# A change to a kernel

A Trainium2 kernel in Tile. Each change is traced through the code before it is run; then its result is given, and at the end why.

## The inputs

The reference program's inputs, by name, type and shape:

~~~text
x: float32 [8, 256, 256]
ctx_768: float32 [8, 256, 192]
mask_BxS2_bk0: bool [8, 256]
L0_attn_wq: float32 [16, 256, 16]
L0_attn_bq: float32 [16, 1, 16]
L0_attn_wk: float32 [16, 256, 16]
L0_attn_bk: float32 [16, 1, 16]
L0_attn_wv: float32 [16, 256, 16]
L0_attn_bv: float32 [16, 1, 16]
L0_attn_wo: float32 [256, 256]
L0_attn_bo: float32 [256]
L0_xattn_Wq: float32 [256, 256]
L0_xattn_bq: float32 [256]
L0_xattn_Wk: float32 [192, 256]
L0_xattn_bk: float32 [256]
L0_xattn_Wv: float32 [192, 256]
L0_xattn_bv: float32 [256]
L0_ffn_gate_w: float32 [256, 8]
L0_ffn_Wg: float32 [8, 256, 512]
L0_ffn_Wu: float32 [8, 256, 512]
L0_ffn_Wd: float32 [8, 512, 256]
L1_attn_Wq: float32 [256, 256]
L1_attn_bq: float32 [256]
L1_attn_Wk: float32 [256, 256]
L1_attn_bk: float32 [256]
L1_attn_Wv: float32 [256, 256]
L1_attn_bv: float32 [256]
L1_attn_Wo: float32 [256, 256]
L1_attn_bo: float32 [256]
L1_xattn_ln_x_g: float32 [192]
L1_xattn_ln_x_b: float32 [192]
L1_xattn_ln_l_g: float32 [256]
L1_xattn_ln_l_b: float32 [256]
L1_xattn_qn_g: float32 [64]
L1_xattn_kn_g: float32 [64]
L1_xattn_Wq: float32 [256, 256]
L1_xattn_Wkv: float32 [512, 192]
L1_xattn_Wlkv: float32 [512, 256]
L1_xattn_Wo: float32 [256, 256]
L1_xattn_bo: float32 [256]
L1_ffn_Wr: float32 [256, 8]
L1_ffn_W1: float32 [8, 256, 1024]
L1_ffn_b1: float32 [8, 1024]
L1_ffn_W2: float32 [8, 1024, 256]
L1_ffn_b2: float32 [8, 256]
L2_attn_w_qkv: float32 [256, 768]
L2_attn_w_out: float32 [256, 256]
L2_xattn_Wq: float32 [256, 512]
L2_xattn_Wk: float32 [192, 512]
L2_xattn_Wv: float32 [192, 512]
L2_xattn_Wo: float32 [512, 256]
L2_xattn_bo: float32 [256]
L2_ffn_Ws1: float32 [256, 128]
L2_ffn_Ws2: float32 [128, 256]
L2_ffn_W1: float32 [8, 256, 128]
L2_ffn_W2: float32 [8, 128, 256]
L2_ffn_Wr: float32 [256, 8]
L3_attn_Wq: float32 [256, 1024]
L3_attn_Wk: float32 [256, 1024]
L3_attn_Wv: float32 [256, 1024]
L3_attn_Wo: float32 [1024, 256]
L3_attn_rel_emb: float32 [32, 16]
L3_xattn_Wq: float32 [256, 1024]
L3_xattn_Wk: float32 [192, 1024]
L3_xattn_Wv: float32 [192, 1024]
L3_xattn_Wo: float32 [1024, 256]
L3_xattn_bo: float32 [256]
L3_ffn_shared_w1: float32 [1024, 256]
L3_ffn_shared_w2: float32 [256, 1024]
L3_ffn_experts_w1: float32 [8, 1024, 256]
L3_ffn_experts_w2: float32 [8, 256, 1024]
L3_ffn_gate_w: float32 [8, 256]
~~~

## The kernel

This version passes the check below. Parts that the changes do not touch are left out, as marked.

~~~python
from contextlib import ExitStack, contextmanager
import numpy as np
import concourse.bass as bass
import concourse.tile as tile
from concourse.ap import dram_disjoint_views
from concourse import mybir
from concourse.masks import make_identity
from concourse._compat import with_exitstack
F32 = mybir.dt.float32
I32 = mybir.dt.int32
U8 = mybir.dt.uint8
AF = mybir.ActivationFunctionType
# ... lines 13 to 15 left out
P = 128
B, S, D, C = 8, 256, 256, 192
NT = S // P
# ... lines 19 to 25 left out
def decoder_kernel(ctx: ExitStack, tc: tile.TileContext, t: dict, out: bass.AP, run=range(12)):
    nc = tc.nc
    const = ctx.enter_context(tc.tile_pool(name="const", bufs=1))
    xpool = ctx.enter_context(tc.tile_pool(name="xpool", bufs=1))
    xtpool = ctx.enter_context(tc.tile_pool(name="xtpool", bufs=6))
    ring = ctx.enter_context(tc.tile_pool(name="ring", bufs=6))
    small = ctx.enter_context(tc.tile_pool(name="small", bufs=4))
    rows = ctx.enter_context(tc.tile_pool(name="rows", bufs=4))
    dram = ctx.enter_context(tc.tile_pool(name="dram", bufs=1, space=bass.MemoryType.DRAM))
    ps = ctx.enter_context(tc.tile_pool(name="ps", bufs=2, space=PSUM))
# ... lines 36 to 41 left out
    def bank(tag, name):
        tag = by_layer[1].get(tag, tag)
        pool = ps if tag in ("mm", "av") else by_layer[0]
        return pool.tile([P, 512], F32, tag=tag, name=name)
# ... lines 46 to 60 left out
    slots = dram.tile([E8 * B * S, D], F32, tag="slots", name="slots")
# ... lines 62 to 78 left out
        xb = xpool.tile([P, NT, D], F32, tag=f"x{b}", name=f"x{b}")
# ... lines 80 to 84 left out
        return ring.tile([P, 2048], F32, tag="w", name=name)
    def wload(dst, src):
        nc.sync.dma_start(out=dst, in_=src)
    def wpart(w, c0, k, cols, src):
        p = src.shape[0] // k
        v = w[:p, c0:c0 + k * cols].rearrange("p (k c) -> p k c", k=k)
        wload(v, src.rearrange("(k p) c -> p k c", p=p))
# ... lines 92 to 94 left out
    def in_order(ins):
        ins = ins.ins
        if ins.engine in chains:
            if chains[ins.engine] is not None:
# ... lines 99 to 112 left out
    def matmul(*args, **kw):
        in_order(nc.tensor.matmul(*args, **kw))
    def transpose(*args):
        in_order(nc.tensor.transpose(*args))
    def evac(dst, src):
        turn[0] += 1
        if turn[0] % 3 == 0:
            nc.scalar.copy(dst, src)
        else:
            dve.tensor_copy(dst, src)
    def leave(dst, src):
        if mybir.EngineType.DVE in chains:
            nc.scalar.copy(dst, src)
        else:
            evac(dst, src)
    def rstd_of(srcs, name):
        n = len(srcs)
        st = small.tile([P, n, 6], F32, tag="st", name=f"st_{name}")
        mv = small.tile([P, n, 2], F32, tag="mv", name=f"mv_{name}")
        for i, s in enumerate(srcs):
# ... lines 133 to 139 left out
    def transpose_x(b, name):
        p, off = b // 2, (b % 2) * S
        if b % 2 == 0:
            xT_next[p] = xtpool.tile([P, 2, 2 * S], F32, tag="xT", name=f"xT{p}_{name}")
        tr = bank("tr", f"xtr_{name}_{b}")
        for c in range(2):
            for q in range(NT):
                transpose(tr[:, c * S + q * P:c * S + (q + 1) * P],
                                    xs[b][:, q, c * P:(c + 1) * P], ident)
        dst, src = xT_next[p][:, :, off:off + S], tr.rearrange("p (c s) -> p c s", c=2)
        if name == "l4":
            for c in range(2):
                nc.scalar.activation(dst[:, c, :], src[:, c, :], AF.Copy,
                                     accum_out=sums5[:, c, b:b + 1])
        else:
            leave(dst, src)
    def norm_stats(b, y, name):
        return (b, y) + rstd_of([y[:, q, :] for q in range(NT)], f"{name}_{b}")
    def norm_scaled(of):
        b, y, mv, rs = of
        for q in range(NT):
            dve.tensor_scalar(xs[b][:, q, :], y[:, q, :], mv[:, q, 0:1], rs[:, q:q + 1],
                                    ALU.subtract, ALU.mult)
    def norm(b, y, name):
        norm_scaled(norm_stats(b, y, name))
    def finish(b, name, last):
        if last:
            nc.sync.dma_start(out=out[b].rearrange("(t p) d -> p t d", p=P), in_=xs[b])
        else:
            transpose_x(b, name)
    def norm_and_transpose(b, y, name, last):
        norm(b, y, name)
        finish(b, name, last)
    def xTb(b):
        return [xT[b // 2][:, c, (b % 2) * S:(b % 2) * S + S] for c in range(2)]
    def proj_T(w, srcs, col0, name):
        pt = bank("mm", name)
        for c in range(2):
            for k, s in enumerate(srcs):
                matmul(pt[:, c * S:(c + 1) * S],
# ... lines 180 to 188 stand in the diff
                                 start=(k == 0), stop=(k == len(srcs) - 1))
        return pt
    def exp_scores(wk, sc, segs, sums, s0, name):
        n = segs[-1][2]
        nm = small.tile([P, 2], F32, tag="nm", name=f"nm_{name}")
        if len(segs) == 2 and segs[0][2] - segs[0][1] == segs[1][2] - segs[1][1]:
            dve.tensor_reduce(nm, sc[:, :n].rearrange("p (a k) -> p a k", a=2), AX.X,
                                    ALU.max, negate=True)
        else:
            for i, (q, lo, hi) in enumerate(segs):
                dve.tensor_reduce(nm[:, i:i + 1], sc[:, lo:hi], AX.X, ALU.max, negate=True)
        ex = wk.tile([P, 512], F32, tag="ex", name=f"ex_{name}", bufs=3)
        for i, (q, lo, hi) in enumerate(segs):
            nc.scalar.activation(ex[:, lo:hi], sc[:, lo:hi], AF.Exp, bias=nm[:, i:i + 1],
                                 accum_out=sums[:, q, s0:s0 + 1])
        return ex
    def keys_first(wk, ex, n, name):
        tr = bank("tr", f"etr_{name}")
        for lo in range(0, n, P):
            transpose(tr[:, lo:lo + P], ex[:, lo:lo + P], ident)
        eT = wk.tile([P, 512], F32, tag="eT", name=f"eT_{name}", bufs=3)
        evac(eT[:, :n], tr[:, :n])
        return eT
    def softmax_av(wk, sc, segs, v, vcol, d, av, acol, sums, s0, name):
        n = segs[-1][2]
        ex = exp_scores(wk, sc, segs, sums, s0, name)
        eT = keys_first(wk, ex, n, name)
        for q, lo, hi in segs:
            nk = (hi - lo) // P
            for k in range(nk):
                matmul(av[:, q * 256 + acol:q * 256 + acol + d],
                                 eT[:, lo + k * P:lo + (k + 1) * P], v[:, k, vcol:vcol + d],
                                 start=(k == 0), stop=(k == nk - 1))
    def normalized(wk, av, sums, nh, d, name):
        rc = small.tile([P, NT, nh], F32, tag="rc", name=f"rc_{name}")
        dve.reciprocal(rc, sums)
        at = wk.tile([P, NT, 256], F32, tag="at", name=f"at_{name}", bufs=2)
# ... lines 226 to 230 left out
    def transposed(wk, at, name, aT_bufs=6):
        tr = bank("tr", f"atr_{name}")
# ... lines 233 to 237 left out
        evac(aT, tr.rearrange("p (c s) -> p c s", c=2))
        return aT
    def project_out_mm(aTs, wo, name):
        po = bank("mm", f"po_{name}")
# ... lines 242 to 247 left out
    def add_x(wk, b, po, bo, name):
        if bo is not None:
            xb = wk.tile([P, NT, D], F32, tag="xb", name=f"xb_{name}", bufs=2)
# ... lines 251 to 259 left out
    def attention16(li, kind, wq, wk_, wv, wo, tabs=None, kbias=None, bv=None, bo=None, last=False):
# ... lines 261 to 264 left out
        with tc.tile_pool(name=f"wk{li}", bufs=2) as wk:
# ... lines 266 to 280 left out
            def masked(dst, src, i):
                scale = hc[:, 4 + i % 2:5 + i % 2] if i < 2 else hc[:, i % 2:i % 2 + 1]
                if tabs is not None:
                    dve.scalar_tensor_tensor(dst, src, scale, tabs[:, i], ALU.mult, ALU.add)
                elif kbias is not None:
                    for c in range(2):
                        nc.scalar.activation(dst[:, c, :], src[:, c, :], AF.Identity, scale=scale,
                                             bias=kbias[:, 2 * i + c:2 * i + c + 1])
                elif i < 2:
                    nc.scalar.activation(dst, src, AF.Copy, scale=scale)
                else:
                    nc.scalar.activation(dst, src, AF.Identity, scale=scale, bias=hc[:, i:i + 1])
            def project_qk(b, k):
                pt = proj_T(wk_ if k else wq, xTb(b), 0, f"p{'qk'[k]}_{li}_{b}")
                return pt.rearrange("p (c s) -> p c s", c=2)
            def leave_qk(b, k, pt):
                for i in (2 * k, 2 * k + 1):
                    tg = wk.tile([P, 2, S], F32, tag=f"qk{i}", name=f"qk{i}_{li}_{b}")
                    masked(tg, pt, i)
                    qk[b, i] = tg
            def leave_v(b, pv):
                vp = vpads[b % 2]
                for e in range(2):
                    dst = vp[:, :, e::2, 16 * e:16 * e + 16]
                    pve = pv.rearrange("p (q h e) -> p q h e", q=NT, e=d)[:, :, e::2, :]
                    for q in range(NT):
                        if bv is not None:
                            dve.tensor_tensor(
                                dst[:, q], pve[:, q],
                                bv.rearrange("p (h e) -> p h e", e=d)[:, e::2, :], ALU.add)
                        else:
                            nc.scalar.copy(dst[:, q], pve[:, q])
            def project_v(b):
                leave_v(b, proj_tok(wv, xTb(b), 0, f"pv_{li}_{b}"))
            def step(i, s, first=lambda: None):
# ... lines 316 to 340 left out
                first()
# ... lines 342 to 367 left out
            def turn_maxima(i):
                b, c = blocks[i]
                tr = bank("mm", f"ntr_{li}_{b}_{c}")
# ... lines 371 to 379 left out
            def attend(i, e, whats):
                b, c = blocks[i]
                if (e, whats[0]) == (0, 0):
                    avs[i] = bank("av", f"av_{li}_{b}_{c}")
                av, vp = avs[i], vpads[b % 2]
                for what in whats:
                    for k in range(2):
                        for j in range(4):
                            h, r = 8 * c + 2 * j + e, 32 * j
                            q0 = P if causal and k == 1 else 0
                            first = e == 0 and what == 0 and k == 0
                            matmul(av[r:r + 32, what * S + q0:(what + 1) * S],
                                   vp[:, k, h, :] if what == 0 else ones[:, e, :],
                                   eTs[i, e, j // 2][:, j % 2, k * S:k * S + S - q0],
                                   start=first, stop=e == 1 and what == 1 and k == 1,
                                   skip_group_check=True)
# ... lines 396 to 406 left out
            with order_of_text(mybir.EngineType.PE, mybir.EngineType.DVE):
# ... lines 408 to 415 left out
                for i, (b, c) in enumerate(blocks):
                    more = b + 1 < B
                    if c == 0:
                        step(i, 0, lambda: normalise(i - 1, 0))
                        normalise(i - 1, 1)
                        if more:
                            pk = project_qk(b + 1, 1)
                        step(i, 1)
                        if more:
                            leave_qk(b + 1, 1, pk)
                            pq = project_qk(b + 1, 0)
                    else:
                        step(i, 0)
                        if b > 0:
                            norm_scaled(ys.pop(b - 1))
# ... lines 431 to 433 left out
                        if more:
                            pv = proj_tok(wv, xTb(b + 1), 0, f"pv_{li}_{b + 1}")
                    step(i, 2)
                    if more:
                        if c == 0:
                            leave_qk(b + 1, 0, pq)
                        else:
                            leave_v(b + 1, pv)
                    attend(i, 0, (0, 1))
                    step(i, 3)
                    if b > 0:
                        if c == 0:
                            po = project_out_mm([aTs.pop(b - 1)], wo, f"{li}_{b - 1}")
# ... lines 447 to 459 left out
                    normalise(len(blocks) - 1, half)
                norm(B - 1, project_out(wk, B - 1, [aTs.pop(B - 1)], wo, bo, f"{li}_{B - 1}"), f"l{li}")
                finish(B - 1, f"l{li}", last)
    def unit_exp(wk, st, nseg, name):
        n = 1024 // nseg
        flat = st.rearrange("p i k -> p (i k)").rearrange("p (g k) -> p g k", g=nseg)
        nm = small.tile([P, 4], F32, tag="nm", name=f"nm_{name}")
        dve.tensor_reduce(nm[:, :nseg], flat, AX.X, ALU.max, negate=True)
        ex = wk.tile([P, 1024], F32, tag="ex", name=f"ex_{name}", bufs=3)
        ex = ex.rearrange("p (g k) -> p g k", g=nseg)
        sums = small.tile([P, 4], F32, tag="us", name=f"us_{name}")
        for g in range(nseg):
            nc.scalar.activation(ex[:, g, :], flat[:, g, :], AF.Exp, bias=nm[:, g:g + 1],
                                 accum_out=sums[:, g:g + 1])
        return ex, sums, nseg, name
    def unit_scale(of):
        ex, sums, nseg, name = of
        rc = small.tile([P, 4], F32, tag="urc", name=f"urc_{name}")
        dve.reciprocal(rc[:, :nseg], sums[:, :nseg])
        nc.gpsimd.tensor_tensor(
            ex, ex, rc[:, :nseg].unsqueeze(2).to_broadcast([P, nseg, 1024 // nseg]), ALU.mult)
        return ex
    def unit_weights(wk, st, nseg, name):
        return unit_scale(unit_exp(wk, st, nseg, name))
    def unit_transposed(wk, blocks, name, eT=None):
        tr = two_banks(f"etr_{name}")
        for i, blk in enumerate(blocks):
            transpose(tr[:, i // 4, (i % 4) * P:(i % 4 + 1) * P], blk, ident)
        if eT is None:
            eT = wk.tile([P, 1024], F32, tag="eT", name=f"eT_{name}", bufs=3)
        leave(eT, tr.rearrange("p i k -> p (i k)"))
        return eT
    def attention64(li, H, wq, wkv, wo, scale, ctx=False, bo=None, rel=None, last=False, behind=None):
        d = 64
        NG = H // 4
        with tc.tile_pool(name=f"wk{li}", bufs=3) as wk, order_of_text(mybir.EngineType.PE):
            bias = rel
# ... lines 497 to 526 stand in the diff
                        r = 64 * i
                        matmul(st[:, i, q * S:(q + 1) * S], qg[r:r + d, c, q * P:(q + 1) * P],
                               kg[r:r + d, c, :], start=True, stop=True)
                if bias is not None:
                    h = 4 * g + 2 * c
                    for q in range(NT):
                        part = st[:, :, q * S:(q + 1) * S]
                        nc.vector.tensor_tensor(part, part,
                                                bias[:, h:h + 2, P * (1 - q):P * (1 - q) + S],
                                                ALU.add)
                exs[n] = unit_weights(wk, st, 4, un)
            def turn_over(n):
                ex = exs.pop(n)
                eTs[n] = unit_transposed(wk, [ex[:, 2 * i + q, k * P:(k + 1) * P] for i in range(2)
                                              for k in range(2) for q in range(NT)],
# ... lines 542 to 548 stand in the diff
                for k in range(2):
                    for i in range(2):
                        matmul(av[64 * i:64 * i + d, c * S:(c + 1) * S],
                               vg[:, k, (2 * c + i) * d:(2 * c + i + 1) * d],
                               eT[:, (2 * i + k) * S:(2 * i + k + 1) * S],
                               start=(k == 0), stop=(k == 1), skip_group_check=True)
                if c == 1:
                    aT = wk.tile([P, 2, S], F32, tag="aT", name=f"aT_{li}_{b}_{g}", bufs=5)
                    evac(aT, av.rearrange("p (c s) -> p c s", c=2))
# ... lines 558 to 571 stand in the diff
                if n >= per + 4 and (n - 4) % per == 0:
                    b = (n - 4) // per - 1
                    finish(b, f"l{li}", last)
                    if behind is not None:
                        later += behind(b)
                if later:
                    later.pop(0)()
            for f in later:
                f()
    def bc8(a, n):
        return a.unsqueeze(2).to_broadcast([P, n, E8])
    def top2(L, n, name):
        vals, hots, ids = [], [], []
        cur = L
        for i in range(2):
            v = small.tile([P, n], F32, tag=f"tv{i}", name=f"tv{i}_{name}")
            dve.tensor_reduce(v, cur, AX.X, ALU.max)
            eq = small.tile([P, n, E8], F32, tag=f"teq{i}", name=f"teq{i}_{name}")
            dve.tensor_tensor(eq, cur, bc8(v, n), ALU.is_equal)
            cand = small.tile([P, n, E8], F32, tag=f"tcd{i}", name=f"tcd{i}_{name}")
            dve.scalar_tensor_tensor(cand, eq, -8.0, iota8[:, :n, :], ALU.mult, ALU.add)
            ix = small.tile([P, n], F32, tag=f"tix{i}", name=f"tix{i}_{name}")
            dve.tensor_reduce(ix, cand, AX.X, ALU.min)
            hot = small.tile([P, n, E8], F32, tag=f"tht{i}", name=f"tht{i}_{name}")
            dve.tensor_tensor(hot, cand, bc8(ix, n), ALU.is_equal)
            vals.append(v)
            hots.append(hot)
            ids.append(ix)
            if i == 0:
                cur = small.tile([P, n, E8], F32, tag="tcur", name=f"tcur_{name}")
                dve.scalar_tensor_tensor(cur, hot, -3.0e38, L, ALU.mult, ALU.add)
        return vals, hots, ids
    def softmax2(vals, n, name):
        df = small.tile([P, n], F32, tag="s2d", name=f"s2d_{name}")
        dve.tensor_tensor(df, vals[1], vals[0], ALU.subtract)
        ee = small.tile([P, n], F32, tag="s2e", name=f"s2e_{name}")
        nc.scalar.activation(ee, df, AF.Exp)
        sm = small.tile([P, n], F32, tag="s2s", name=f"s2s_{name}")
        dve.tensor_scalar(sm, ee, 1.0, None, ALU.add)
        p1 = small.tile([P, n], F32, tag="s2p", name=f"s2p_{name}")
        dve.reciprocal(p1, sm)
        p2 = small.tile([P, n], F32, tag="s2q", name=f"s2q_{name}")
        dve.tensor_tensor(p2, ee, p1, ALU.mult)
        return p1, p2
    def token_logits(xTp, wr, name):
        pl = bank("tr", f"pl_{name}")
        for i in range(2 * NT):
            for c in range(2):
                nc.tensor.matmul(pl[:, i * E8:(i + 1) * E8], xTp[:, c, i * P:(i + 1) * P],
                                 wr[:, c, :], start=(c == 0), stop=(c == 1))
# ... lines 622 to 624 left out
    def top2_gates(p, wr, gates, name, trunc):
        n = 2 * NT
        L = token_logits(xT[p], wr, name)
        vals, hots, _ = top2(L, n, name)
# ... lines 629 to 640 left out
    def load_router(name):
        wr = const.tile([P, 2, E8], F32, tag=name, name=f"c_{name}")
        nc.sync.dma_start(out=wr, in_=t[name].rearrange("(c p) e -> p c e", p=P))
        return wr
    def add_expert(p, h, nf, w2, gates, e, name):
        for half in range(2):
            b = 2 * p + half
            py = bank("av", f"py_{name}_{half}")
# ... lines 649 to 653 left out
            if gates is None:
# ... lines 655 to 661 left out
    def hidden(p, w1, f, tag, name):
        ph = bank(tag, name)
# ... lines 664 to 667 left out
    def weights16(name, ws):
        w = wtile(name)
        return [wpart(w, 512 * i, 2, 256, src) for i, src in enumerate(ws)]
# ... lines 671 to 682 left out
        return tabs
    def l0_attn(last):
        wq, wk_, wv, wo = weights16("w0a", [t[f"L0_attn_{n}"] for n in ("wq", "wk", "wv", "wo")])
        kbias = const.tile([P, 4, 2], F32, tag="kb0", name="kb0")
        for i, n in enumerate(("bq", "bk")):
            col = load_cols(f"L0_attn_{n}", 2)
            for e in range(2):
                j = e if n == "bk" else 4 + e
                nc.gpsimd.tensor_tensor(kbias[:, 2 * i + e, :], col,
                                        hc[:, j:j + 1].to_broadcast([P, 2]), ALU.mult)
                if n == "bk":
                    nc.gpsimd.tensor_tensor(kbias[:, 2 + e, :], kbias[:, 2 + e, :],
                                            hc[:, 2 + e:3 + e].to_broadcast([P, 2]), ALU.add)
        attention16(0, "bias", wq, wk_, wv, wo, kbias=kbias.rearrange("p i c -> p (i c)"),
                    bv=load_row("L0_attn_bv", D), bo=load_row("L0_attn_bo", D), last=last)
    def clear_slots():
        routed["clear"] = True
        zero = wtile("zero")
        nc.gpsimd.memset(zero, 0.0)
        n = E8 * B * S // 16
        for i in range(16):
            nc.sync.dma_start(out=slots[i * n:(i + 1) * n].rearrange("(p r) d -> p (r d)", p=P), in_=zero)
    def l0_xattn(last):
        w = wtile("w0x")
        wq = wpart(w, 0, 2, 256, t["L0_xattn_Wq"])
        wkv = ctx_weights([w], [(0, 512), (0, 768), (0, 1024)], 256, t["L0_xattn_Wk"],
                          t["L0_xattn_Wv"])
        bq, bk = load_cols("L0_xattn_bq", 2), load_cols("L0_xattn_bk", 2)
        bqs = const.tile([P, 2], F32, tag="bqs1", name="bqs1")
        nc.gpsimd.tensor_scalar(bqs, bq, 1.0 / 16.0, None, ALU.mult)
        bv = load_row("L0_xattn_bv", D)
        clear_slots()
        with tc.tile_pool(name="wk1", bufs=3) as wk:
            for b in range(B):
                nm = f"1_{b}"
                pq = proj_T(wq, xTb(b), 0, f"pq_{nm}")
                qg = wk.tile([P, 2, S], F32, tag="qg", name=f"qg_{nm}")
# ... lines 720 to 726 stand in the diff
                                            None, ALU.add)
                vg = wk.tile([P, NT, D], F32, tag="vg", name=f"vg_{nm}")
                nc.vector.tensor_tensor(vg, pv.rearrange("p (q d) -> p q d", q=NT),
                                        bv.unsqueeze(1).to_broadcast([P, NT, D]), ALU.add)
                sc = bank("sc", f"sc_{nm}")
                for q in range(NT):
                    for c in range(2):
                        nc.tensor.matmul(sc[:, q * S:(q + 1) * S], qg[:, c, q * P:(q + 1) * P],
                                         kg[:, c, :], start=(c == 0), stop=(c == 1))
                av = bank("av", f"av_{nm}")
                sums = small.tile([P, NT, 1], F32, tag="sums", name=f"sums_{nm}")
                softmax_av(wk, sc, ALL_KEYS, vg, 0, D, av, 0, sums, 0, nm)
                rc = small.tile([P, NT, 1], F32, tag="rc", name=f"rc_{nm}")
                nc.vector.reciprocal(rc, sums)
                y = wk.tile([P, NT, D], F32, tag="y", name=f"y_{nm}", bufs=2)
                for q in range(NT):
                    nc.vector.scalar_tensor_tensor(y[:, q, :], av[:, q * D:(q + 1) * D], rc[:, q, :],
                                                   xs[b][:, q, :], ALU.mult, ALU.add)
                norm_and_transpose(b, y, "l1", last)
    def l0_ffn(last):
        NF = 4
        wr = load_router("L0_ffn_gate_w")
        with tc.tile_pool(name="wk2", bufs=2) as wk:
            gates = []
            for p in range(NB2):
                g = wk.tile([P, 2 * NT, E8], F32, tag=f"gate{p}", name=f"g2_{p}", bufs=1)
                L = token_logits(xT[p], wr, f"2_{p}")
                n = 2 * NT
                mx = small.tile([P, n], F32, tag="amx", name=f"amx_{p}")
                nc.vector.tensor_reduce(mx, L, AX.X, ALU.max)
                nc.vector.tensor_tensor(L, L, bc8(mx, n), ALU.subtract)
                ex = small.tile([P, n, E8], F32, tag="aex", name=f"aex_{p}")
                nc.scalar.activation(ex, L, AF.Exp)
                sm = small.tile([P, n], F32, tag="asm", name=f"asm_{p}")
                nc.vector.tensor_reduce(sm, ex, AX.X, ALU.add)
                rc = small.tile([P, n], F32, tag="arc", name=f"arc_{p}")
                nc.vector.reciprocal(rc, sm)
                nc.vector.tensor_tensor(g, ex, bc8(rc, n), ALU.mult)
                gates.append(g)
            for e in range(E8):
# ... lines 767 to 770 left out
                for p in range(NB2):
                    h = wk.tile([P, NF, 512], F32, tag="h", name=f"h2_{e}_{p}")
                    for f in range(NF):
                        pg = hidden(p, wg, f, "mm", f"pg_{e}_{p}_{f}")
# ... lines 775 to 782 left out
    def l1_attn(last):
        wq, wk_, wv, wo = weights16("w3a", [t[f"L1_attn_{n}"] for n in ("Wq", "Wk", "Wv", "Wo")])
        tabs = add_biases16(wtile("w3t"), "alibi", "L1_attn")
        attention16(3, "alibi", wq, wk_, wv, wo, tabs=tabs, bv=load_row("L1_attn_bv", D),
                    bo=load_row("L1_attn_bo", D), last=last)
    def l1_xattn(last):
        H, d = 4, 64
        wa, wb = wtile("w4a"), wtile("w4b")
        wq = wpart(wa, 0, 2, 256, t["L1_xattn_Wq"])
        wkv = wpart(wa, 512, 2, 512, t["L1_xattn_Wkv"])
# ... lines 793 to 799 left out
        with tc.tile_pool(name="wk4", bufs=2) as wk:
# ... lines 801 to 804 left out
            def front_stats(b):
                nm = f"4_{b}"
                cb = wk.tile([P, NT, C], F32, tag="cb", name=f"cb_{nm}")
                nc.sync.dma_start(out=cb, in_=t["ctx"][b].rearrange("(t p) d -> p t d", p=P))
                front[b] = {"stats": [
                    (src, n, name) + rstd_of([src[:, q, :] for q in range(NT)], name)
                    for src, n, name in ((xs[b], D, f"l{nm}"), (cb, C, f"c{nm}"))]}
            def front_norms(b):
                nm, zs = f"4_{b}", []
                for src, n, name, mv, rs in front[b].pop("stats"):
                    z = wk.tile([P, NT, n], F32, tag=f"z{n}", name=f"z_{name}", bufs=1)
                    for q in range(NT):
                        dve.tensor_scalar(z[:, q, :], src[:, q, :], mv[:, q, 0:1], rs[:, q:q + 1],
# ... lines 818 to 824 left out
            def front_sources(b):
                nm = f"4_{b}"
                for i, (z, w, tag) in enumerate(zip(front[b].pop("z"), (P, CK), ("lT", "cT"))):
                    tr = bank("tr", f"{tag}tr_{nm}")
# ... lines 829 to 833 left out
                    for c in range(2):
# ... lines 835 to 838 left out
                        else:
                            nc.scalar.activation(zT[:, c, :], tr[:w, c * S:(c + 1) * S],
                                                 AF.Identity, bias=o, scale=g)
                    front[b][tag] = [zT[:, c, :] for c in range(2)]
            def front_project(b):
# ... lines 844 to 847 left out
                for i, (w, s) in enumerate(((wq, f["lT"]), (wkv, f["cT"]), (wlkv, f["lT"]))):
                    pt = proj_tok(w, s, 0, f"pqk_{nm}_{i}").rearrange("p (h e) -> p h e", e=d)
                    sq = wk.tile([P, n, d], F32, tag="sq", name=f"sq_{nm}_{i}")
                    nc.scalar.activation(sq, pt, AF.Square)
                    nc.scalar.copy(raw[:, i], pt)
# ... lines 853 to 863 left out
            def front_values(b):
                nm, f = f"4_{b}", front[b]
                vg = wk.tile([P, 2 * NT, 256], F32, tag="vg4", name=f"vg_{nm}")
                for i, (w, s) in enumerate(((wkv, f.pop("cT")), (wlkv, f.pop("lT")))):
                    pv = proj_tok(w, s, 256, f"pv_{nm}_{i}")
                    nc.scalar.copy(vg[:, i * NT:(i + 1) * NT, :],
                                   pv.rearrange("p (q d) -> p q d", q=NT))
                f["v"] = vg
            def front_heads(b):
                nm, f = f"4_{b}", front[b]
                raw = f.pop("raw")
                qT = wk.tile([P, 2, S], F32, tag="qT", name=f"qT_{nm}")
                tr = bank("tr", f"qtr_{nm}")
# ... lines 877 to 880 left out
                nc.scalar.activation(qT, tr.rearrange("p (c s) -> p c s", c=2), AF.Copy, scale=gq)
                kT = wk.tile([P, 2, 2 * S], F32, tag="kT", name=f"kT_{nm}")
                for c in range(2):
                    tr = bank("tr", f"ktr_{nm}_{c}")
# ... lines 885 to 889 left out
            units = [(b, c, q) for b in range(B) for c in range(2) for q in range(NT)]
            exs, eTs, avs, aTs, ys = {}, {}, {}, {}, {}
            def scores(n):
                b, c, q = units[n]
# ... lines 894 to 902 left out
            def turn_over(n):
                b, c, q = units[n]
                ex = exs.pop(n)[0]
# ... lines 906 to 910 left out
            def attend(n):
                b, c, q = units[n]
                if q == 0:
                    return
                vg, eT = front[b]["v"], eTs.pop((b, c))
                if c == 0:
                    avs[b] = bank("av", f"av_4_{b}")
                av = avs[b]
                for k in range(4):
                    for i in range(2):
                        matmul(av[64 * i:64 * i + d, c * S:(c + 1) * S],
                               vg[:, k, (2 * c + i) * d:(2 * c + i + 1) * d],
                               eT[:, :, 4 * i + k, :],
                               start=(k == 0), stop=(k == 3), skip_group_check=True)
                if c == 1:
                    aTs[b] = wk.tile([P, 2, S], F32, tag="aT", name=f"aT_4_{b}")
                    nc.scalar.copy(aTs[b], avs.pop(b).rearrange("p (c s) -> p c s", c=2))
                    del front[b]
            with order_of_text(mybir.EngineType.PE, mybir.EngineType.DVE):
# ... lines 930 to 936 left out
                for n in range(len(units) + 5):
                    b, j = n // 4, n % 4
                    if n < len(units):
                        scores(n)
                    if j == 0 and b - 2 in ys:
                        norm_scaled(ys.pop(b - 2))
                    if b + 1 < B:
                        (front_sources, front_project, front_values, front_heads)[j](b + 1)
                    if b + 2 < B:
                        if j == 2:
                            front_stats(b + 2)
                        elif j == 3:
                            front_norms(b + 2)
                    if n < len(units):
                        unit_scale(exs[n])
                    if 0 <= n - 2 < len(units):
                        turn_over(n - 2)
                    if 0 <= n - 3 < len(units):
                        attend(n - 3)
                    if j == 3 and b > 0:
                        y = project_out(wk, b - 1, [aTs.pop(b - 1)], wo, bo, f"4_{b - 1}")
# ... lines 958 to 965 left out
    def choose(b0, b1):
        n = b1 - b0
        if not chosen:
            chosen["wr"] = load_router("L1_ffn_Wr")
# ... lines 970 to 973 left out
        pl = bank("tr", f"pl_5_{b0}")
        for c in range(2):
            part = small.tile([P, n, E8], F32, tag="pr5", name=f"pr_5_{b0}_{c}")
            nc.gpsimd.tensor_tensor(part, sums5[:, c, b0:b1].unsqueeze(2).to_broadcast([P, n, E8]),
                                    chosen["wr"][:, c:c + 1, :].to_broadcast([P, n, E8]), ALU.mult)
# ... lines 979 to 982 left out
        vals, _, ids = top2(L, n, f"5_{b0}")
# ... lines 984 to 988 left out
    def fetch(j):
        got = []
        for n in ("w1", "w2", "b"):
# ... lines 992 to 996 left out
            got.append(w)
        chosen["w", j] = got
    def l1_ffn(last):
# ... lines 1000 to 1007 left out
        with tc.tile_pool(name="wk5", bufs=2) as wk, order_of_text(mybir.EngineType.PE):
            hs = {}
            def rise(j):
# ... lines 1011 to 1013 left out
                srcs = xTb(j // 2)
                for g in range(NF // 2):
                    ph = bank("mm" if g % 2 else "sc", f"ph_5_{j}_{g}")
                    for i in range(2):
                        f = 2 * g + i
                        for c in range(2):
                            matmul(ph[:, i * S:(i + 1) * S], w1[:, c, f * P:(f + 1) * P], srcs[c],
# ... lines 1021 to 1025 left out
            def fall(j):
                b, k, h = j // 2, j % 2, hs.pop(j)
                _, w2, bs = chosen.pop(("w", j))
                w2, b2 = w2.rearrange("p (f d) -> p f d", f=NF), bs[:, :D]
                py = bank("av", f"py_5_{j}")
# ... lines 1031 to 1039 left out
            for j in range(2 * B):
# ... lines 1041 to 1047 left out
                elif j == 1:
# ... lines 1049 to 1055 left out
    def l2_attn(last):
        wq, wk_, wv, wo = weights16("w6a", [t[f"L2_attn_{n}"] for n in ("wq", "wk", "wv", "w_out")])
        attention16(6, "causal", wq, wk_, wv, wo, last=last)
    def l2_xattn(last):
        wa, wb = wtile("w7a"), wtile("w7b")
        wq = wpart(wa, 0, 2, 512, t["L2_xattn_Wq"])
        wkv = ctx_weights([wa, wb], [(0, 1024), (0, 1536), (1, 0)], 512, t["L2_xattn_Wk"],
# ... lines 1063 to 1065 left out
        attention64(7, 8, wq, wkv, wo, 0.125, ctx=True, bo=load_row("L2_xattn_bo", D), last=last)
    def l2_ffn(last):
        wr = load_router("L2_ffn_Wr")
        tiles = [wtile("w8a"), wtile("w8b"), wtile("w8c")]
        w1s, w2s = [], []
        for e in range(E8 + 1):
            w, c0 = tiles[e // 4], (e % 4) * 512
            w1s.append(wpart(w, c0, 2, P, t["L2_ffn_Ws1"] if e == 0 else t["L2_ffn_W1"][e - 1]))
            w2s.append(wpart(w, c0 + 256, 1, D, t["L2_ffn_Ws2"] if e == 0 else t["L2_ffn_W2"][e - 1]))
        with tc.tile_pool(name="wk8", bufs=3) as wk:
            for p in range(NB2):
                gates = wk.tile([P, 2 * NT, E8], F32, tag="gate", name=f"g8_{p}")
                top2_gates(p, wr, gates, f"8_{p}", True)
                for e in range(E8 + 1):
                    ph = hidden(p, w1s[e], 0, "mm" if e % 2 else "sc", f"ph8_{p}_{e}")
# ... lines 1081 to 1087 left out
    def relative_bias():
        W = S + P
        w = wtile("w9r")
        hot, emb, line = w[:32, 0:512], w[:32, 512:528], w[:16, 1024:1536]
        wload(hot, t["buckets"])
        wload(emb, t["L3_attn_rel_emb"])
        pb = bank("mm", "pb9")
# ... lines 1095 to 1099 left out
        for g in range(4):
            src = lines[4 * g:4 * g + 4]
            win = bass.AP(src.tensor, src.offset + P - 1, [[511, P], [512 * P, 4], [1, W]])
            nc.sync.dma_start(out=bias[:, 4 * g:4 * g + 4, :], in_=win)
        rel9.append(bias)
    def l3_attn(last):
        ws = [wtile(f"w9{c}") for c in "abcd"]
        wq = wpart(ws[0], 0, 2, 1024, t["L3_attn_Wq"])
# ... lines 1108 to 1112 left out
        attention64(9, 16, wq, (wk_, wv), wo, 1.0, rel=rel9[0], last=last)
    def l3_xattn(last):
        ws = [wtile(f"w10{c}") for c in "abcd"]
        wq = wpart(ws[0], 0, 2, 1024, t["L3_xattn_Wq"])
        wkv = ctx_weights(ws, [(1, 0), (2, 0), (1, 1024)], 1024, t["L3_xattn_Wk"], t["L3_xattn_Wv"])
        wo = wpart(ws[3], 0, 8, 256, t["L3_xattn_Wo"])
        route_setup()
        attention64(10, 16, wq, wkv, wo, 0.125, ctx=True, bo=load_row("L3_xattn_bo", D), last=last,
                    behind=lambda b: route_pair(b // 2, xT_next[b // 2]) if b % 2 and not last else [])
    before = allones = k256 = e2048 = tile_no = place_no = None
    def route_setup():
# ... lines 1124 to 1126 left out
        before = keep([P, P], "before")
# ... lines 1128 to 1145 left out
        routed["wr"] = load_router("L3_ffn_gate_w")
# ... lines 1147 to 1153 left out
    def route_pair(p, xTp):
        scatters = []
        r, n, nm = routed, 2 * NT, f"11_{p}"
        part = slice(n * p, n * (p + 1))
        L = token_logits(xTp, r["wr"], nm)
        vals, hots, _ = top2(L, n, nm)
        both = small.tile([P, n, E8], F32, tag="both", name=f"both_{nm}")
        nc.vector.tensor_tensor(both, hots[0], hots[1], ALU.add)
        bank_ = bank("tr", f"rank_{nm}")
# ... lines 1163 to 1190 left out
    def route_tiles():
# ... lines 1192 to 1195 left out
        tiles = keep([P, E8], "tiles")
        nc.vector.tensor_reduce(tiles, over, AX.X, ALU.add)
# ... lines 1198 to 1200 left out
        nc.vector.tensor_copy(ends[0][:, 8:], tiles)
# ... lines 1202 to 1210 left out
        of = keep(full, "of")
# ... lines 1212 to 1228 left out
        first = of_tile(base, "first")
        nc.vector.scalar_tensor_tensor(first, no, 256.0, first, ALU.mult, ALU.add)
# ... lines 1231 to 1235 left out
        nc.vector.tensor_tensor(xrow, first.unsqueeze(2).to_broadcast(both),
# ... lines 1237 to 1253 left out
    def l3_ffn(last):
        NF = 8
        if "pool" not in routed:
            routed["pool"] = ctx.enter_context(tc.tile_pool(name="route", bufs=1))
# ... lines 1258 to 1263 left out
        with tc.tile_pool(name="wk11", bufs=2) as wk:
# ... lines 1265 to 1279 left out
            def perceptron(srcs, w, name):
# ... lines 1281 to 1283 left out
                for g in range(NF // 2):
                    ph = bank("mm" if g % 2 else "sc", f"ph11_{name}_{g}")
                    for i in range(2):
                        for c in range(2):
                            f = 2 * g + i
                            nc.tensor.matmul(ph[:, i * S:(i + 1) * S], w1[:, c, f * P:(f + 1) * P],
                                             srcs[c], start=(c == 0), stop=(c == 1))
                    nc.scalar.activation(h[:, 2 * g:2 * g + 2, :].rearrange("p a s -> p (a s)"), ph,
                                         AF.Silu)
                py = bank("av", f"py11_{name}")
# ... lines 1294 to 1306 left out
            def turn_tile(j):
                xg = placed[j]
                tr = bank("tr", f"xgtr_{j}")
# ... lines 1310 to 1316 left out
            mixed, got = {}, {}
# ... lines 1318 to 1320 left out
            def shared(b):
                py = perceptron(xTb(b), w, f"s{b}")
                src = mixed.get(b, xs[b])
                nc.vector.tensor_tensor(mixed.get(b) or mix_tile(b), py, src, ALU.add)
            def gather(b, k, q):
                if q == 0:
                    got[b, k] = wk.tile([P, NT, D], F32, tag=f"got{k}", name=f"got{k}_{b}", bufs=3)
                i = b * NT + q
                nc.gpsimd.indirect_dma_start(
                    out=got[b, k][:, q, :], out_offset=None, in_=given,
                    in_offset=bass.IndirectOffsetOnAxis(ap=where[k][:, i:i + 1], axis=0))
            def combine(b):
                src = mixed.get(b, xs[b])
                if b not in mixed:
                    mix_tile(b)
                for k in range(2):
                    for q in range(NT):
                        i = b * NT + q
                        nc.vector.scalar_tensor_tensor(mixed[b][:, q, :], got[b, k][:, q, :],
                                                       share[k][:, i:i + 1], src[:, q, :],
                                                       ALU.mult, ALU.add)
                    src = mixed[b]
# ... lines 1343 to 1350 left out
            for j in range(NTILES):
                if j + 2 < NTILES:
                    load_tile(j + 2)
                    fetch_weights(j + 2)
                elif j + 2 == NTILES:
                    w = shared_weights("s1")
                if j + 1 < NTILES:
                    turn_tile(j + 1)
                py = perceptron(placed.pop(j), fetched.pop(j), str(j))
                yo = wk.tile([P, NT, D], F32, tag="yo", name=f"yo_{j}")
                nc.vector.tensor_copy(yo, py)
                nc.sync.dma_start(out=given[j * 256:(j + 1) * 256].rearrange("(q p) d -> p q d", p=P), in_=yo)
            todo = [(b, k, q) for b in range(B) for k in range(2) for q in range(NT)]
            for b in range(FIRST, B + 1):
                if b < B:
                    n = -(-len(todo) // max(B - 1 - b, 1))
                    for item in todo[:n]:
                        gather(*item)
                        if item[1:] == (1, NT - 1):
                            combine(item[0])
                            if item[0] < b:
                                norm_and_transpose(item[0], mixed[item[0]], "l11", last)
                    todo = todo[n:]
                    ahead = b in mixed
                    shared(b)
                    if ahead:
                        norm_and_transpose(b, mixed[b], "l11", last)
                    else:
                        pace = small.tile([P, 1], F32, tag="pace", name=f"pace_{b}")
                        nc.gpsimd.tensor_copy(pace, mixed[b][:, 0, 0:1])
    ctxT = const.tile([P, 2, B * S], F32, tag="ctxT", name="ctxT")
    def ctxTb(b):
        return [ctxT[:, c, b * S:(b + 1) * S] for c in range(2)]
    def project_ctx(ws, b, col0, name):
        wkm, wvm, wr = ws
        main, rem = ctxTb(b)
        pk, pv = bank("mm", f"pk_{name}"), bank("mm", f"pv_{name}")
        for c in range(2):
            matmul(pk[:, c * S:(c + 1) * S], wkm[:, col0 + c * P:col0 + (c + 1) * P], main,
                   start=(c == 0), stop=False, skip_group_check=True)
# ... lines 1391 to 1402 stand in the diff
                                       ((0, wk_[P:C]), (64, wv[P:C])))):
            for r, src in parts:
                wload(w[tl][r:r + src.shape[0], c:c + n], src)
            got.append(w[tl][:, c:c + n])
        return got
    with banks():
        for b in range(B):
            transpose_x(b, "in")
    nc.sync.dma_start(out=ctxT[:, 0, :], in_=t["ctxT"][0:P])
    for i in range(2):
        nc.sync.dma_start(out=ctxT[64 * i:64 * i + 64, 1, :], in_=t["ctxT"][P:C])
    layers = [l0_attn, l0_xattn, l0_ffn, l1_attn, l1_xattn, l1_ffn,
              l2_attn, l2_xattn, l2_ffn, l3_attn, l3_xattn, l3_ffn]
    biases = ExitStack()
    pool9, rel9 = [], []
    for i in run:
        xT[:] = xT_next
        if i == 10:
            routed["pool"] = ctx.enter_context(tc.tile_pool(name="route", bufs=1))
        if i in (7, 9) and not pool9:
            pool9.append(biases.enter_context(tc.tile_pool(name="bias", bufs=1)))
        with banks(**({"tr": "mm", "sc": "mm"} if i in (0, 3, 4, 6, 7, 9, 10) else {})):
            layers[i](i == run[-1])
        if i == 9:
            biases.close()
def _cols(v, n):
    return np.ascontiguousarray(v.reshape(n, P).T)
def _strips():
    z = np.zeros((4, 32, 6), np.float32)
    z[:, :16, 0] = z[:, 16:, 1] = 1.0
    z[:, 17, 2] = z[:, 1, 3] = 1.0
    z[:, :, 4:] = 0.25 * z[:, :, :2]
    return z.reshape(P, 6)
def _tables():
    slopes = (1.0 / 2.0 ** (np.arange(16, dtype=np.float32) / np.float32(16))).astype(np.float32)
    pos = np.arange(S, dtype=np.float32)
    tab = np.zeros((P, 4, 2, S), np.float32)
    for h in range(16):
# ... lines 1441 to 1463 left out
def _arrays(i):
# ... lines 1465 to 1467 left out
    a["ctx"] = f["ctx_768"]
# ... lines 1469 to 1472 left out
    for n in ("wq", "wk", "wv"):
# ... lines 1474 to 1500 left out
    for i, n in enumerate(("wq", "wk", "wv")):
# ... lines 1502 to 1533 left out
~~~

## The check

Each version is built for the chip and then run in the instruction-level simulator with its race detector on. The run must end, and the outputs must be finite and agree with the reference within bounds. A version can fail by a data race, a semaphore race, a deadlock, NaN or inf, wrong values, a read of memory that it has not written, or a refusal by the build. The simulator fills memory that was never written with NaN and refuses most reads of bytes that still belong to an earlier tile. Tile gives a tile its slot at its first write; tiles of one tag take their slots in the order in which the code first writes them, while other ready work may be reordered; a deadlock over slots is found when the kernel is built.

## Change 1, to the kernel above

~~~diff
--- before.py
+++ after.py
@@ -180,9 +180,10 @@
                                  w[:, k, col0 + c * P:col0 + (c + 1) * P], s,
                                  start=(k == 0), stop=(k == len(srcs) - 1))
         return pt
-    def proj_tok(w, srcs, col0, name):
-        pt = bank("mm", name)
-        for q in range(NT):
+    def proj_tok(w, srcs, col0, name, tiles=range(NT), pt=None):
+        if pt is None:
+            pt = bank("mm", name)
+        for q in tiles:
             for k, s in enumerate(srcs):
                 matmul(pt[:, q * 256:(q + 1) * 256], s[:, q * P:(q + 1) * P],
                                  w[:, k, col0:col0 + 256],
@@ -497,30 +498,40 @@
             def project(b, g):
                 src = xTb(b)
                 gn = f"{li}_{b}_{g}"
-                pq = proj_T(wq, src, g * 256, f"pq_{gn}")
-                qg = wk.tile([P, 2, S], F32, tag="qg", name=f"qg_{gn}")
-                nc.scalar.activation(qg, pq.rearrange("p (c s) -> p c s", c=2), AF.Copy,
-                                     scale=scale)
-                if ctx:
-                    pk, pv = project_ctx(wkv, b, g * 256, gn)
-                else:
-                    pk = proj_T(wkv[0], src, g * 256, f"pk_{gn}")
-                    pv = None
-                kg = wk.tile([P, 2, S], F32, tag="kg", name=f"kg_{gn}")
-                nc.vector.tensor_copy(kg, pk.rearrange("p (c s) -> p c s", c=2))
-                if pv is None:
-                    pv = proj_tok(wkv[1], src, g * 256, f"pv_{gn}")
-                vg = wk.tile([P, NT, 256], F32, tag="vg", name=f"vg_{gn}")
-                evac(vg, pv.rearrange("p (q d) -> p q d", q=NT))
-                return qg, kg, vg
+                got = groups[b, g] = {}
+                def leave_kv(pk, pv):
+                    kg = got["k"] = wk.tile([P, 2, S], F32, tag="kg", name=f"kg_{gn}")
+                    nc.vector.tensor_copy(kg, pk.rearrange("p (c s) -> p c s", c=2))
+                    if pv is not None:
+                        leave_v(pv)
+                def leave_v(pv):
+                    vg = got["v"] = wk.tile([P, NT, 256], F32, tag="vg", name=f"vg_{gn}")
+                    evac(vg, pv.rearrange("p (q d) -> p q d", q=NT))
+                def first():
+                    if ctx:
+                        got["p"] = project_ctx(wkv, b, g * 256, gn)
+                    else:
+                        leave_kv(proj_T(wkv[0], src, g * 256, f"pk_{gn}"), None)
+                        got["p"] = proj_tok(wkv[1], src, g * 256, f"pv_{gn}", range(1))
+                def second():
+                    if ctx:
+                        pk, pv, rest = got.pop("p")
+                        rest()
+                        leave_kv(pk, pv)
+                def third():
+                    if not ctx:
+                        leave_v(proj_tok(wkv[1], src, g * 256, "", range(1, NT), got.pop("p")))
+                    pq = proj_T(wq, src, g * 256, f"pq_{gn}")
+                    qg = got["q"] = wk.tile([P, 2, S], F32, tag="qg", name=f"qg_{gn}")
+                    nc.scalar.activation(qg, pq.rearrange("p (c s) -> p c s", c=2), AF.Copy,
+                                         scale=scale)
+                return first, second, third
             units = [(b, g, c) for b in range(B) for g in range(NG) for c in range(2)]
             groups, exs, eTs, avs, aTs = {}, {}, {}, {}, {}
             def scores(n):
                 b, g, c = units[n]
                 un = f"{li}_{b}_{g}_{c}"
-                if c == 1 and n + 1 < len(units):
-                    groups[units[n + 1][:2]] = project(*units[n + 1][:2])
-                qg, kg, _ = groups[b, g]
+                qg, kg = groups[b, g]["q"], groups[b, g]["k"]
                 st = two_banks(f"s_{un}")
                 for q in range(NT):
                     for i in range(2):
@@ -542,7 +553,7 @@
                                          "_".join(map(str, (li,) + units[n])))
             def attend(n):
                 b, g, c = units[n]
-                vg = groups[b, g][2]
+                vg = groups[b, g]["v"]
                 if c == 0:
                     avs[b, g] = bank("av", f"av_{li}_{b}_{g}")
                 av, eT = avs[b, g], eTs.pop(n)
@@ -558,14 +569,25 @@
                     aTs.setdefault(b, []).append(aT)
             per = 2 * NG
             later = []
-            groups[units[0][:2]] = project(*units[0][:2])
+            for f in project(*units[0][:2]):
+                f()
+            parts = None
             for n in range(len(units) + 5):
+                c = n % 2
+                if c == 0:
+                    parts = project(*units[n + 2][:2]) if n + 2 < len(units) else None
+                elif parts:
+                    parts[1]()
                 if n < len(units):
                     scores(n)
+                if c == 1 and parts:
+                    parts[2]()
                 if 0 <= n - 2 < len(units):
                     turn_over(n - 2)
                 if 0 <= n - 3 < len(units):
                     attend(n - 3)
+                if c == 0 and parts:
+                    parts[0]()
                 if n >= per + 3 and (n - 3) % per == 0:
                     b = (n - 3) // per - 1
                     norm(b, project_out(wk, b, aTs.pop(b), wo, bo, f"{li}_{b}"), f"l{li}")
@@ -720,7 +742,8 @@
                 for c in range(2):
                     nc.scalar.activation(qg[:, c, :], pq[:, c * S:(c + 1) * S], AF.Identity,
                                          bias=bqs[:, c:c + 1], scale=1.0 / 16.0)
-                pk, pv = project_ctx(wkv, b, 0, nm)
+                pk, pv, rest = project_ctx(wkv, b, 0, nm)
+                rest()
                 kg = wk.tile([P, 2, S], F32, tag="kg", name=f"kg_{nm}")
                 for c in range(2):
                     nc.vector.tensor_scalar(kg[:, c, :], pk[:, c * S:(c + 1) * S], bk[:, c:c + 1],
@@ -1391,12 +1414,13 @@
         for q in range(NT):
             matmul(pv[:, q * 256:(q + 1) * 256], main[:, q * P:(q + 1) * P],
                    wvm[:, col0:col0 + 256], start=(q == 0), stop=False, skip_group_check=True)
-        for i in range(2):
-            matmul(pk[:, i * S:(i + 1) * S], wr[0:64, col0 + i * P:col0 + (i + 1) * P], rem[0:64, :],
-                   start=False, stop=(i == 1), skip_group_check=True)
-            matmul(pv[:, i * 256:(i + 1) * 256], rem[64:P, i * P:(i + 1) * P],
-                   wr[64:P, col0:col0 + 256], start=False, stop=(i == 1), skip_group_check=True)
-        return pk, pv
+        def rest():
+            for i in range(2):
+                matmul(pk[:, i * S:(i + 1) * S], wr[0:64, col0 + i * P:col0 + (i + 1) * P],
+                       rem[0:64, :], start=False, stop=(i == 1), skip_group_check=True)
+                matmul(pv[:, i * 256:(i + 1) * 256], rem[64:P, i * P:(i + 1) * P],
+                       wr[64:P, col0:col0 + 256], start=False, stop=(i == 1), skip_group_check=True)
+        return pk, pv, rest
     def ctx_weights(w, c0, n, wk_, wv):
         got = []
         for (tl, c), parts in zip(c0, (((0, wk_[0:P]),), ((0, wv[0:P]),),
~~~

### Trace

1. The diff, hunk by hunk.
 - Hunk 1: `proj_tok` gains `tiles` and `pt`. It can fill half of a `mm` bank and be called again for the other half.
 - Hunk 2: in `attention64`, `project` returns closures `first, second, third`. It touches tags `qg`, `kg`, `vg` (pool `wk`, bufs=3), `mm` banks, and the dict `groups[b, g]`. `scores` no longer calls `project`.
 - Hunk 3: `attend` reads `groups[b, g]["v"]`.
 - Hunk 4: the main loop places the three parts. Part 0 runs after `attend` on even n, part 1 before `scores` on odd n, part 2 after `scores` on odd n.
 - Hunk 5: `l0_xattn` unpacks three values and calls `rest()`.
 - Hunk 6: `project_ctx` returns its last four matmuls as the closure `rest`.

2. Hunk 1: does splitting `pv` over q damage accumulation? Part 0 with `range(1)` writes columns 0:256, with start at k=0 and stop at the last k. Part 2 writes columns 256:512 of the same tile, and its start clears the bits of the whole bank. The Trainium skill's PSUM page says that `first_mm` clears bits and leaves data, so the closed first half keeps its values and nothing accumulates onto it again. Other callers get `range(NT)` and a new bank. The empty name goes unused because `pt` is given. Closed.

3. Hunk 6: `pk` gets start only at c=0 and `pv` only at q=0. `rest` uses `start=False` on both halves. Matmuls issued between the parts go to other tiles, and two live tiles never share a bank, so no foreign `first_mm` clears these bits. Numerically, delaying `rest` changes nothing. Operands are unchanged: `wr[0:64]` with `rem[0:64]`, and `wr[64:P]` with `rem[64:P]`.

4. Hunk 5: `rest()` follows directly in `l0_xattn`, before the `kg` evacuation. The matmuls keep their old order. Closed.

5. Names: are `q`, `k`, `v` present before they are read? At start `for f in project(*units[0][:2]): f()` fills group (0,0). At n=0 `parts` is for unit 2, group (0,1), and its part 0 runs after `scores(0)`. At n=1 part 1 runs, then `scores(1)` on (0,0), then part 2. At n=2 `scores` reads (0,1)'s `q` and `k`, both set. In layer 7, NG=2, so there are 32 units. At n=30, 32 < 32 is false and `parts=None`, so nothing more runs. From n=31 to 36 `parts` remains None. In layer 9 `second` does nothing, and `third` pops `p`. Names close.

6. SBUF slots: `vg` has three. At odd n, the group of unit n+1 is allocated while the groups of n and n-3 are live; for n=5 these are groups 3, 2 and 1. The slot reused is group 0's, last read by `attend(1)` at n=4. That comes earlier on PE, so it closes. `qg` and `kg` have shorter lives, ending in `scores`.

7. PSUM slots, tag `mm`. Layers 7, 9 and 10 run under `banks(tr="mm", sc="mm")`. `bank` maps the tag with `by_layer[1].get(tag, tag)` and takes `ps` for `mm`, where `bufs=2`. So `proj_T`, `project_ctx`, `project_out_mm` and every `bank("tr", ...)` share two slots. Which bank requests fall while a split projection is open?

8. Layer 9 first. In `first`, `pk` is allocated, written and evacuated by the `kg` copy on VectorE; `pv` is allocated and half written. One slot remains held. On an even n `finish` may follow, and its `tr` tile takes the slot that `pk` leaves once the `kg` copy is done. That copy waits only for matmuls already issued and for an old `kg`. Then `third` fills `pv`, evacuates it, and `pq` follows. `project_out` at odd n comes after `third`. One held slot is survivable here.

9. Layer 7, ctx=True. `first` is `got["p"] = project_ctx(...)`: `pk` and `pv` both come from `mm`, and both are written by the `main` matmuls. Both slots are now occupied. Their release needs `leave_kv(pk, pv)`, which reads them after `rest()`, and both calls stand in `second`, in the next, odd trip. Does anything request `mm` between?
 - n=0: after part 0, the conditions on `per` fail (per=4) and `later` is empty. At n=1 part 1 runs first. Clean.
 - n=4 and n=6: n >= 8 is false for `finish`. Clean.
 - n=7: the norm branch, (7-3)%4=0 and 7>=7, calls `project_out` for b=0. It is an odd trip, so `leave_kv` and the `pq` evacuation are already in the text. Clean.
 - n=8: `units[10]` exists, so `parts[0]()` allocates `pk` and `pv` for group (2,1). Then `n >= per + 4 and (n - 4) % per == 0` holds, b=0, and `finish(0, "l7", last)` runs.

10. `finish` with `last` false calls `transpose_x(0, "l7")`. It takes `bank("tr", ...)`, which is an `mm` tile, the third one. Its first write is `transpose(tr[:, ...], ...)`, a PE instruction that needs a slot. Both slots belong to `pk` and `pv` of (2,1).

11. Could the scheduler run `rest()` ahead of the transposes to free a slot? `attention64` opens `order_of_text(mybir.EngineType.PE)`, and both `transpose` and `matmul` pass through `in_order`, which looks at `chains[ins.engine]`. The lines that add the edge are left out, but the printed context name and the chain test show PE instructions linked in text order. `rest()` is called at n=9, after the n=8 transposes. The cycle is: transpose needs the slot; the slot needs `pk` or `pv` to be evacuated; evacuation needs `rest`'s matmuls; those stand behind the transpose on PE.

12. Did the old text have this? There `project` issued and evacuated everything inside `scores`, so no `mm` tile was open at `finish`. The hazard is new. An escape exists only where `last` is true for layer 7, since `finish` then issues a DMA. The default `run=range(12)` makes `last` true for layer 11 only.

13. Layer 10: per=8. At n=12, `parts[0]()` again holds both slots, then `finish(0)` asks for a third. The `behind` call also uses `bank("tr")` in `route_pair`. Same cycle, met later.

14. Weighing. The accumulation bits, names and SBUF slots hold. The slot cycle at layer 7, n=8 does not depend on timing: two `mm` slots, three tiles, PE in text order. Slots are assigned while the kernel is built, so the build is expected to find the deadlock before any simulation. The residual doubt is the left-out edge code of `in_order` and the body of `banks`. Forecast: deadlock.

Verdict before the run: it deadlocks (chance of passing: 5 in 100).

### Result

The version deadlocked.

~~~text
DeadlockException: Deadlock detected!
Tile xb_7_3_13690 (needed by I-13691, InstTensorTensor from kernel.py::252) is waiting for a slot of tag 'xb' of pool 'wk7' (bufs=2); all of that tag's slots are held by xb_7_1_13283, xb_7_2_13486.
Tile xtr_l7_0_13135 (needed by I-13136, InstMatmult from kernel.py::116) is waiting for a slot of tag 'mm' of pool 'ps' (bufs=2); all of that tag's slots are held by pk_7_2_1_13128, pv_7_2_1_13129.
Tile w9b_15369 (needed by I-15373, InstDMACopy from kernel.py::87) is waiting for a slot of tag 'w' of pool 'ring' (bufs=6); all of that tag's slots are held by w7a_12718, w7b_12719, w8a_14379, w8b_14380, w8c_14381, w9a_15368.
If the tiles on a line above must be live at the same time, raise bufs= for their tag or give some of them another tag.
  line 1554, in kernel: with tile.TileContext(nc) as tc:
~~~

## Trying a fix

Steps 9 to 11 found it: `xtr_l7_0` needs an `mm` slot, and `pk_7_2_1` and `pv_7_2_1` hold both. The `xb` and `w` lines are its consequences. Running part 0 last in the even trip keeps the split and covers step 13's layer 10 too.

~~~diff
--- before.py
+++ after.py
@@ -587,6 +587,4 @@
                 if 0 <= n - 3 < len(units):
                     attend(n - 3)
-                if c == 0 and parts:
-                    parts[0]()
                 if n >= per + 3 and (n - 3) % per == 0:
                     b = (n - 3) // per - 1
@@ -599,4 +597,6 @@
                 if later:
                     later.pop(0)()
+                if c == 0 and parts:
+                    parts[0]()
             for f in later:
                 f()
~~~

After part 0 the next text is part 1 of the odd trip, which completes and evacuates `pk` and `pv` in layers 7 and 10. In layer 9 only `scores` intervenes while one `pv` is open. `project_out` falls on odd trips, after part 2. Tile counts do not rise. The residual risk is a left-out body, such as `two_banks` or `route_pair`, that holds an `mm` tile longer, or a second fault behind this one. Both look small. Chance of passing: 91 in 100.

The patched version passed the check.

The run confirms that the whole program builds and computes right with part 0 last in the trip; the patched version was not run on a chip. The patch cures the fault for the check. It gives up having part 0 ahead of `finish` in PE text order, and keeps the three closures. In layers 7 and 10 the loop now places no PE instruction between part 0 and part 1, so deferring `rest` separates nothing there; part 2 still stands behind `scores`. In layer 9 the projection of `pv` still spans `scores`. The reading of the `xb` and `w` lines as consequences rests partly on left-out lines, and both are gone. No other printed place needs mending.

## Why change 1 failed

The rule is that an `mm` tile left open must not have its completing matmuls behind, in PE text order, a request that no free slot can serve. It comes from `bufs=2`, `order_of_text(mybir.EngineType.PE)` and the build's message. Before change 1, `project` placed the evacuation of all its `mm` tiles in the text before it returned, which protected the same `finish` lines.

On a chip. The build stops while the instructions are being ordered, so no program exists and nothing reaches a chip.

The trace in hindsight. Steps 9 to 11 decided it, and they hold. Step 11 rested on the left-out edge code of `in_order`; the result is consistent with the PE order assumed there. The body of `banks` was also unseen, and the message settles that `tr` was served from `mm` of pool `ps`.

Step 13 expected the same fault in layer 10, at n=12 with per=8. The failing message does not show it. The patched version moves part 0 behind `finish` in the shared loop, so that layer is covered, and it passed.

To carry over. When a change leaves PSUM tiles open across a later part of a software-pipelined loop, list every request for the same tag, aliases such as `tr` to `mm` included, that comes in text order between the first write and the evacuation, on the trips where rarer branches such as `finish` fire, and compare open tiles with bufs.
